# A change to a kernel

A Trainium2 kernel in Tile. Each change is traced through the code before it is run; then its result is given, and at the end why.

## The inputs

From the reference program:

~~~python
kernel_name = 'mk_conv_seq_d2_conv_nhwc64_547b87'
~~~

The reference program's inputs, by name, type and shape:

~~~text
x: float32 [8, 32, 32, 64]
L0_conv_W_curv: float32 [64, 64]
L0_conv_b_curv: float32 [64]
L0_conv_fn_gamma: float32 [64]
L0_conv_fn_beta: float32 [64]
L0_conv_W_det: float32 [64, 64]
L0_conv_b_det: float32 [64]
L0_conv_dw1: float32 [3, 3, 1, 64]
L0_conv_dw2: float32 [3, 3, 1, 64]
L0_conv_bn_gamma: float32 [64]
L0_conv_bn_beta: float32 [64]
L0_conv_W_coeff: float32 [128, 4]
L0_conv_b_coeff: float32 [4]
L0_conv_generators: float32 [4, 64, 64]
L0_conv_W_geo: float32 [384, 64]
L0_conv_b_geo: float32 [64]
L0_conv_W_hol: float32 [3, 64]
L0_conv_b_hol: float32 [64]
L0_conv_W_gate: float32 [64, 64]
L0_conv_b_gate: float32 [64]
L0_conv_layer_scale: float32 [64]
L1_conv_W_curv: float32 [64, 64]
L1_conv_b_curv: float32 [64]
L1_conv_fn_gamma: float32 [64]
L1_conv_fn_beta: float32 [64]
L1_conv_W_det: float32 [64, 64]
L1_conv_b_det: float32 [64]
L1_conv_dw1: float32 [3, 3, 1, 64]
L1_conv_dw2: float32 [3, 3, 1, 64]
L1_conv_bn_gamma: float32 [64]
L1_conv_bn_beta: float32 [64]
L1_conv_W_coeff: float32 [128, 4]
L1_conv_b_coeff: float32 [4]
L1_conv_generators: float32 [4, 64, 64]
L1_conv_W_geo: float32 [384, 64]
L1_conv_b_geo: float32 [64]
L1_conv_W_hol: float32 [3, 64]
L1_conv_b_hol: float32 [64]
L1_conv_W_gate: float32 [64, 64]
L1_conv_b_gate: float32 [64]
L1_conv_layer_scale: float32 [64]
~~~

## The kernel

This version passes the check below. Lines that stand in the diff are not repeated here, as marked.

~~~python
from contextlib import ExitStack
import concourse.bass as bass
import concourse.tile as tile
from concourse import mybir
from concourse._compat import with_exitstack
F32 = mybir.dt.float32
AF = mybir.ActivationFunctionType
ALU = mybir.AluOpType
# ... lines 9 to 15 stand in the diff
EPS = 1e-6
P = 128
NW = 341
O1, O2, O3, O4 = 1, 5, 21, 85
VW = NW + 16
# ... lines 21 to 238 stand in the diff
                t[:, O3:O4].rearrange("p (a b c) -> p a b c", a=4, b=4),
                q[:, O3:O4].rearrange("p (c b a) -> p a b c", a=4, b=4),
                -1.0,
            )
# ... lines 243 to 324 stand in the diff
            b1.unsqueeze(2).to_broadcast([P, 8, 4, 4]),
            ALU.mult,
        )
        v2 = v[:, 0:8, O2:O3]
        tt(v2, a2, b2, ALU.add)
        tt(v2, v2, t2.rearrange("p j a b -> p j (a b)"), ALU.add)
        v3 = v[:, 0:8, O3:O4]
        tt(
            v3.rearrange("p j (a b) -> p j a b", a=4),
            a1.unsqueeze(3).to_broadcast([P, 8, 4, 16]),
# ... lines 335 to 341 stand in the diff
            b1.unsqueeze(2).to_broadcast([P, 8, 16, 4]),
            ALU.mult,
        )
        tt(v3, v3, t3.rearrange("p (j c) -> p j c", j=8), ALU.add)
        tt(
            v[:, 0:8, O4:NW].rearrange("p j (a b) -> p j a b", a=16),
            a2.unsqueeze(3).to_broadcast([P, 8, 16, 16]),
# ... lines 349 to 370 stand in the diff
        if mi == 0:
            nc.vector.scalar_tensor_tensor(
# ... lines 373 to 498 stand in the diff
    half = np.kron(np.eye(2), np.ones((64, 64)))
    c[:, C_CEN : C_CEN + 128] = np.eye(128) - half / 64
    for q in range(4):
        for h in range(2):
            for g in range(4):
                c[32 * q + 4 * h + g, C_SEL + g * 128 + h * 64 : C_SEL + g * 128 + (h + 1) * 64] = 1.0
    for h in range(2):
        c[h * 64 : (h + 1) * 64, C_MV + h] = 1.0 / 64
        c[h * 64 : (h + 1) * 64, C_MC + h] = 0.01 / 64
        for j in range(32):
            c[h * 64 + h * 32 + j, C_IDH + j] = 1.0
    return c
def _layer(np, inputs, li):
    w = {k[len(f"L{li}_conv_") :]: np.asarray(v) for k, v in inputs.items() if k.startswith(f"L{li}_conv_")}
    geo = w["W_geo"].reshape(6, 64, 64)
    mats = [w["W_curv"], w["W_det"]] + [np.roll(w["W_det"], s, axis=1) for s in SHIFTS] + [w["W_gate"]]
    mats += list(geo) + [np.roll(geo[2 * i + 1], s, axis=0) for i, s in enumerate(SHIFTS)]
    mats += list(w["generators"]) + [g.T for g in w["generators"]]
    mats += [w["W_coeff"][:64], w["W_coeff"][64:]]
    pack = np.concatenate(mats, axis=1)
    vecs = [w["b_curv"], w["fn_gamma"], w["fn_beta"], w["b_det"]] + [np.roll(w["b_det"], s) for s in SHIFTS]
    vecs += [w[n] for n in ("bn_gamma", "bn_beta", "b_geo", "b_hol", "b_gate", "layer_scale")] + [w["W_hol"][0]]
    vec = np.concatenate(
        [np.stack(vecs, axis=1), w["dw1"].reshape(9, 64).T, w["dw2"].reshape(9, 64).T], axis=1
    )
    bco = np.zeros((P, 1), np.float32)
    for q in range(4):
        for h in range(2):
            bco[32 * q + 4 * h : 32 * q + 4 * h + 4, 0] = w["b_coeff"]
    return {"pack": pack, "vec": vec, "whol": w["W_hol"].reshape(192), "bco": bco}
def kernel(**inputs):
    import numpy as _np
    import concourse.bacc as _bacc
    import concourse.tile as _tile
    from concourse import mybir as _mybir
    from concourse.bass_utils import run_bass_kernel_spmd as _run
    nc = _bacc.Bacc("TRN2", target_bir_lowering=False, num_devices=1)
    arrays = {}
    def given(name, a):
        a = _np.ascontiguousarray(a)
        arrays[name] = a
        return nc.dram_tensor(name, a.shape, _mybir.dt.from_np(a.dtype), kind="ExternalInput").ap()
    x = given("in_x", _np.asarray(inputs["x"]).reshape(B * S, D))
    consts = given("in_const", _constants(_np))
    layers = [_layer(_np, inputs, li) for li in range(2)]
    args = [[given(f"in_{n}{li}", w[n]) for li, w in enumerate(layers)] for n in ("pack", "vec", "whol", "bco")]
    out = nc.dram_tensor("out_0", (B * S, D), _mybir.dt.float32, kind="ExternalOutput").ap()
    with _tile.TileContext(nc) as tc:
        conv_seq_kernel(tc, x, consts, *args, out)
    r = _run(nc, [arrays], core_ids=[0])
    return _np.asarray(r.results[0]["out_0"]).reshape(B, HH, WW, D)
~~~

## The check

Each version is built for the chip and then run in the instruction-level simulator with its race detector on. The run must end, and the outputs must be finite and agree with the reference within bounds. A version can fail by a data race, a semaphore race, a deadlock, NaN or inf, wrong values, a read of memory that it has not written, or a refusal by the build. The simulator fills memory that was never written with NaN and refuses most reads of bytes that still belong to an earlier tile. Tile gives a tile its slot at its first write; tiles of one tag take their slots in the order in which the code first writes them, while other ready work may be reordered; a deadlock over slots is found when the kernel is built.

## Change 1, to the kernel above

~~~diff
--- before.py
+++ after.py
@@ -9,7 +9,6 @@
 B, HH, WW, D = 8, 32, 32, 64
 S = HH * WW
 NB = B // 2
-NCH = 8
 CH = 512
 G = 4
 SHIFTS = (1, 2, 4)
@@ -21,218 +20,234 @@
 MT = ((0, 128), (128, 128), (256, 85))
 M_GEO, M_GEOR, M_GN, M_GT, M_END = 6, 12, 15, 19, 23
 NRAW = M_END * 64 + 8
-B_CURV, B_DET, B_R, B_GATE, B_GEO, B_G, B_END = 0, 1, 2, 5, 6, 9, 13
+B_CURV, B_DET, B_R, B_GATE, B_GEO, B_G, B_END = 0, 1, 2, 5, 6, 10, 14
 (V_BCURV, V_GAMMA, V_BETA, V_BDET, V_BR, V_BNG, V_BNB, V_BGEO, V_BHOL, V_BGATE, V_LS, V_WH0) = (
     0, 1, 2, 3, 4, 7, 8, 9, 10, 11, 12, 13)
 V_DW1, V_DW2, V_END = 14, 23, 32
 C_ID, C_CEN, C_SEL, C_MV, C_MC, C_IDH, C_END = 0, 128, 256, 768, 770, 772, 804
+K_MV, K_MC, K_IDH, K_END = 256, 258, 260, 292
 @with_exitstack
 def conv_seq_kernel(ctx: ExitStack, tc: tile.TileContext, x, consts, packs, vecs, whols, bcoefs, out):
     nc = tc.nc
     keep = ctx.enter_context(tc.tile_pool(name="keep", bufs=1))
     lay = ctx.enter_context(tc.tile_pool(name="lay", bufs=2))
-    big = ctx.enter_context(tc.tile_pool(name="big", bufs=2))
     work = ctx.enter_context(tc.tile_pool(name="work", bufs=2))
+    dram = ctx.enter_context(tc.tile_pool(name="dram", bufs=2, space=bass.MemoryType.DRAM))
     ps = ctx.enter_context(tc.tile_pool(name="ps", bufs=5, space=bass.MemoryType.PSUM))
     acc = ctx.enter_context(tc.tile_pool(name="acc", bufs=3, space=bass.MemoryType.PSUM))
     counter = [0]
     def name(s):
         counter[0] += 1
         return f"{s}_{counter[0]}"
-    def bank():
-        return ps.tile([P, CH], F32, tag="ps", name=name("ps"))
-    def small(n=CH):
-        return work.tile([P, n], F32, tag="small", name=name("small"), bufs=6)
-    def wide():
-        return work.tile([P, G, CH], F32, tag="wide", name=name("wide"))
-    cst = keep.tile([P, C_END], F32, tag="cst", name="cst")
-    nc.sync.dma_start(cst, consts)
+    def bank(s="ps"):
+        return ps.tile([P, CH], F32, tag="ps", name=name(s))
+    def small(s):
+        return work.tile([P, CH], F32, tag="small", name=name(s), bufs=12)
+    def wide(s):
+        return work.tile([P, G, CH], F32, tag="wide", name=name(s), bufs=4)
+    cst = keep.tile([P, K_END], F32, tag="cst", name="cst")
+    nc.sync.dma_start(cst[:, 0:256], consts[:, 0:256])
+    nc.scalar.dma_start(cst[:, 256:K_END], consts[:, C_MV:C_END])
     ident = cst[:, C_ID : C_ID + 128]
     center = cst[:, C_CEN : C_CEN + 128]
     eps_t = keep.tile([P, 1], F32, tag="eps", name="eps_t")
     nc.vector.memset(eps_t, EPS)
-    X = keep.tile([P, NCH * CH], F32, tag="X", name="X")
-    XN = keep.tile([P, NB, HH + 2, WW + 2], F32, tag="XN", name="XN")
-    Y1 = keep.tile([P, NB, HH + 2, WW + 2], F32, tag="Y1", name="Y1")
-    GEO = keep.tile([P, NCH * CH], F32, tag="GEO", name="GEO")
-    C8 = keep.tile([P, S], F32, tag="C8", name="C8")
-    for t in (XN, Y1):
-        nc.gpsimd.memset(t[:, :, 0, :], 0.0)
-        nc.gpsimd.memset(t[:, :, HH + 1, :], 0.0)
-        nc.gpsimd.memset(t[:, :, 1 : HH + 1, 0], 0.0)
-        nc.gpsimd.memset(t[:, :, 1 : HH + 1, WW + 1], 0.0)
-    def cols(k):
-        return slice(k * CH, (k + 1) * CH)
-    def rows(t, k):
-        r = 1 + (k % 2) * 16
-        return t[:, k // 2, r : r + 16, 1 : WW + 1]
-    def rows128(t, k, n):
-        r = 1 + (k % 2) * 16 + 4 * n
-        return t[:, k // 2, r : r + 4, 1 : WW + 1]
+    mv = keep.tile([P, 2, 32], F32, tag="mv", name="mv")
+    nc.vector.memset(mv, 0.0)
+    sel = keep.tile([P, 4, 128], F32, tag="sel", name="sel")
+    nc.vector.memset(sel, 0.0)
+    for i in range(4):
+        nc.scalar.dma_start(sel[32 * i : 32 * i + 32, i, :], consts[32 * i : 32 * i + 32, C_SEL : C_SEL + 128])
+    for i in range(2):
+        nc.vector.tensor_copy(mv[:, i, 0:8:4], cst[:, K_MV + 2 * i : K_MV + 2 * i + 2])
+    X = keep.tile([P, NB * S], F32, tag="X", name="X")
+    XNs = [keep.tile([P, HH + 2, WW + 2], F32, tag=f"XN{i}", name=f"XN{i}") for i in range(2)]
+    Y1s = [keep.tile([P, HH + 2, WW + 2], F32, tag=f"Y{i}", name=f"Y{i}") for i in range(2)]
+    for t in XNs + Y1s:
+        nc.gpsimd.memset(t[:, 0, :], 0.0)
+        nc.gpsimd.memset(t[:, HH + 1, :], 0.0)
+        nc.gpsimd.memset(t[:, 1 : HH + 1, 0], 0.0)
+        nc.gpsimd.memset(t[:, 1 : HH + 1, WW + 1], 0.0)
+    def cols(q, c):
+        return X[:, q * S + c * CH : q * S + (c + 1) * CH]
+    def rows(t, c):
+        return t[:, 1 + c * 16 : 17 + c * 16, 1 : WW + 1]
     def img(ap):
         return ap.rearrange("p (r w) -> p r w", w=WW)
-    xr = x.rearrange("(h c p n) d -> c p h n d", h=2, c=NCH, p=P)
-    outr = out.rearrange("(h c p n) d -> c p h (n d)", h=2, c=NCH, p=P)
-    def load_chunk(k):
-        xin = work.tile([P, 4, 2, 64], F32, tag="small", name=name("xin"), bufs=6)
-        for h in range(2):
-            nc.sync.dma_start(xin[:, :, h, :], xr[k, :, h])
+    xr = x.rearrange("(h c p n) d -> c p h n d", h=2, c=2 * NB, p=P)
+    outr = out.rearrange("(h c p n) d -> c p h (n d)", h=2, c=2 * NB, p=P)
+    def load_chunk(q, c):
+        xin = work.tile([P, 4, 2, 64], F32, tag="small", name=name("xin"), bufs=12)
+        for h in range(2):
+            (nc.sync, nc.scalar)[h].dma_start(xin[:, :, h, :], xr[2 * q + c, :, h])
         pt = bank()
         for n in range(4):
             nc.tensor.transpose(pt[:, n * 128 : (n + 1) * 128], xin[:, n].rearrange("p h d -> p (h d)"), ident)
         nc.vector.tensor_copy(
-            X[:, cols(k)].rearrange("p (t n) -> p n t", n=4), pt.rearrange("p (n t) -> p n t", n=4)
+            cols(q, c).rearrange("p (t n) -> p n t", n=4), pt.rearrange("p (n t) -> p n t", n=4)
         )
-    def store_chunk(k):
+    def store_chunk(q, c):
         pt = bank()
-        xv = X[:, cols(k)].rearrange("p (t n) -> p n t", n=4)
+        xv = cols(q, c).rearrange("p (t n) -> p n t", n=4)
         for n in range(4):
             nc.tensor.transpose(pt[:, n * 128 : (n + 1) * 128], xv[:, n, :], ident)
-        yo = work.tile([P, 2, 256], F32, tag="small", name=name("yo"), bufs=6)
-        pv = pt.rearrange("p (n h d) -> p h n d", n=4, h=2)
-        yv = yo.rearrange("p h (n d) -> p h n d", n=4)
-        nc.scalar.copy(yv[:, 0], pv[:, 0])
-        nc.vector.tensor_copy(yv[:, 1], pv[:, 1])
-        nc.sync.dma_start(outr[k], yo)
+        yo = work.tile([P, 2, 256], F32, tag="small", name=name("yo"), bufs=12)
+        nc.scalar.copy(yo.rearrange("p h (n d) -> p h n d", n=4), pt.rearrange("p (n h d) -> p h n d", n=4, h=2))
+        nc.sync.dma_start(outr[2 * q + c], yo)
     class Layer:
         pass
     def prepare(li):
         L = Layer()
-        raw = work.tile([P, NRAW], F32, tag="cbc", name=f"raw{li}")
+        rawt = wide(f"raw{li}")
+        raw = rawt.rearrange("p g n -> p (g n)")[:, 0:NRAW]
         vec = lay.tile([P, V_END], F32, tag="vec", name=f"vec{li}")
+        rolled = small(f"rolled{li}")[:, 0:384].rearrange("p (s t d) -> p s t d", s=3, t=2)
         for h in range(2):
             nc.sync.dma_start(raw[h * 64 : (h + 1) * 64, :], packs[li])
             nc.scalar.dma_start(vec[h * 64 : (h + 1) * 64, :], vecs[li])
+            for i, s in enumerate(SHIFTS):
+                g = packs[li][:, (M_GEO + 2 * i) * 64 : (M_GEO + 2 * i + 2) * 64].rearrange("p (t d) -> p t d", t=2)
+                nc.scalar.dma_start(rolled[h * 64 : h * 64 + 64 - s, i], g[s:64])
+                nc.scalar.dma_start(rolled[h * 64 + 64 - s : (h + 1) * 64, i], g[0:s])
         wh = lay.tile([P, 192], F32, tag="wh", name=f"wh{li}")
         nc.scalar.dma_start(wh, whols[li].partition_broadcast(P))
-        bco = lay.tile([P, 1], F32, tag="bco", name=f"bco{li}")
-        nc.scalar.dma_start(bco, bcoefs[li])
+        bco = lay.tile([8, 1], F32, tag="bco", name=f"bco{li}")
+        nc.scalar.dma_start(bco, bcoefs[li][0:8])
         m = raw[:, 0 : M_END * 64].rearrange("p (m d) -> p m d", d=64)
-        bd = lay.tile([P, B_END, 128], F32, tag="bd", name=f"bd{li}")
-        nc.gpsimd.memset(bd, 0.0)
+        bd = lay.tile([P, B_END, 64], F32, tag="bd", name=f"bd{li}")
+        tt = nc.vector.tensor_tensor
+        nc.scalar.copy(bd[:, B_CURV : B_DET + 1], m[:, 0:2])
+        nc.scalar.copy(bd[:, B_GATE], m[:, 5])
+        tt(bd[:, B_R : B_R + 3], m[:, 2:5], m[:, 1:2].to_broadcast([P, 3, 64]), ALU.add)
         geo = m[:, M_GEO : M_GEO + 6].rearrange("p (s t) d -> p t s d", t=2)
-        gdiff = work.tile([P, 3, 64], F32, tag="small", name=name("gdiff"), bufs=6)
-        nc.vector.tensor_sub(gdiff, geo[:, 1], m[:, M_GEOR : M_GEOR + 3])
-        ga = work.tile([P, G, 64], F32, tag="small", name=name("ga"), bufs=6)
-        nc.vector.tensor_sub(ga, m[:, M_GT : M_GT + G], m[:, M_GN : M_GN + G])
-        co = lay.tile([P, 2, 8], F32, tag="co", name=f"co{li}")
-        nc.vector.memset(co, 0.0)
-        for h in range(2):
-            r, c = slice(h * 64, (h + 1) * 64), slice(h * 64, (h + 1) * 64)
-            nc.scalar.copy(bd[r, 0:B_GEO, c], m[r, 0:6])
-            nc.vector.tensor_add(bd[r, B_GEO : B_GEO + 3, c], geo[r, 0], gdiff[r])
-            nc.vector.tensor_scalar_mul(bd[r, B_G : B_G + G, c], ga[r], 0.1)
-            nc.scalar.copy(co[r, 0, 4 * h : 4 * h + 4], raw[r, M_END * 64 : M_END * 64 + 4])
-            nc.vector.tensor_scalar_mul(
-                co[r, 1, 4 * h : 4 * h + 4], raw[r, M_END * 64 + 4 : M_END * 64 + 8], 0.1
-            )
+        kk = small("kk")[:, 0:192].rearrange("p (s d) -> p s d", s=3)
+        kr = small("kr")[:, 0:192].rearrange("p (s d) -> p s d", s=3)
+        tt(kk, geo[:, 1], m[:, M_GEOR : M_GEOR + 3], ALU.subtract)
+        tt(kk, kk, geo[:, 0], ALU.add)
+        tt(kr, rolled[:, :, 1], geo[:, 1], ALU.subtract)
+        tt(kr, kr, rolled[:, :, 0], ALU.add)
+        nc.vector.tensor_scalar_mul(bd[:, B_GEO : B_GEO + 3], kk, 0.5)
+        tt(kr, kr, kk, ALU.add)
+        tt(kr[:, 0], kr[:, 0], kr[:, 1], ALU.add)
+        tt(kr[:, 0], kr[:, 0], kr[:, 2], ALU.add)
+        nc.vector.tensor_scalar_mul(bd[:, B_GEO + 3], kr[:, 0], -0.5)
+        ga = small("ga")[:, 0:256].rearrange("p (g d) -> p g d", g=G)
+        tt(ga, m[:, M_GT : M_GT + G], m[:, M_GN : M_GN + G], ALU.subtract)
+        nc.vector.tensor_scalar_mul(bd[:, B_G : B_G + G], ga, 0.1)
         gw = lay.tile([P, G, 64], F32, tag="gw", name=f"gw{li}")
         nc.vector.tensor_scalar_mul(gw, ga, -0.1)
+        co = lay.tile([P, 3, 8], F32, tag="co", name=f"co{li}")
+        nc.vector.memset(co, 0.0)
+        for h in range(2):
+            r = slice(h * 64, (h + 1) * 64)
+            for f in range(2):
+                o = 4 * (h ^ f)
+                nc.scalar.copy(co[r, f, o : o + 4], raw[r, M_END * 64 : M_END * 64 + 4])
+            nc.vector.tensor_scalar_mul(
+                co[r, 2, 4 * h : 4 * h + 4], raw[r, M_END * 64 + 4 : M_END * 64 + 8], 0.1
+            )
+        br = lay.tile([P, 3], F32, tag="br", name=f"br{li}")
+        tt(br, vec[:, V_BR : V_BR + 3], vec[:, V_BDET : V_BDET + 1].to_broadcast([P, 3]), ALU.add)
         dw2 = lay.tile([P, 9], F32, tag="dw2", name=f"dw2_{li}")
         nc.vector.tensor_scalar_mul(dw2, vec[:, V_DW2 : V_DW2 + 9], vec[:, V_BNG : V_BNG + 1])
         hbc = lay.tile([P, 1], F32, tag="hbc", name=f"hbc{li}")
-        nc.vector.tensor_add(hbc, vec[:, V_BHOL : V_BHOL + 1], vec[:, V_BGEO : V_BGEO + 1])
-        nc.vector.tensor_add(hbc, hbc, vec[:, V_WH0 : V_WH0 + 1])
+        tt(hbc, vec[:, V_BHOL : V_BHOL + 1], vec[:, V_BGEO : V_BGEO + 1], ALU.add)
+        tt(hbc, hbc, vec[:, V_WH0 : V_WH0 + 1], ALU.add)
         nc.vector.tensor_scalar_mul(wh, wh, 1.0 / (S * D))
-        L.vec, L.wh, L.bco, L.bd, L.co, L.gw, L.dw2, L.hbc = vec, wh, bco, bd, co, gw, dw2, hbc
+        wh4 = lay.tile([P, 64], F32, tag="wh4", name=f"wh4_{li}")
+        nc.vector.tensor_scalar_mul(wh4, wh[:, 64:128], 0.5)
+        L.vec, L.wh, L.wh4, L.bco, L.bd, L.co, L.gw, L.dw2, L.hbc, L.br = vec, wh, wh4, bco, bd, co, gw, dw2, hbc, br
         return L
     def v1(L, i):
         return L.vec[:, i : i + 1]
-    def w(L, i):
-        return L.bd[:, i, :]
-    def stats_chunk(L, k, st):
-        pc = bank()
-        nc.tensor.matmul(pc, w(L, B_CURV), X[:, cols(k)], start=True, stop=True)
-        nc.scalar.activation(rows(Y1, k), img(pc), AF.Tanh, bias=v1(L, V_BCURV))
-        px = bank()
-        nc.tensor.matmul(px, center, X[:, cols(k)], start=True, stop=True)
-        nc.vector.tensor_copy(rows(XN, k), img(px))
-        sq = small()
-        nc.scalar.activation(sq, px, AF.Square)
-        t2 = small()
-        nc.gpsimd.tensor_mul(img(t2), rows(Y1, k), rows(Y1, k))
-        for n in range(4):
-            c = (4 * k + n) * 2
-            nc.tensor.matmul(
-                st[:, c : c + 2], sq[:, n * 128 : (n + 1) * 128], cst[:, C_MV : C_MV + 2], start=True, stop=True
-            )
-            nc.tensor.matmul(
-                st[:, 64 + c : 66 + c], t2[:, n * 128 : (n + 1) * 128], cst[:, C_MC : C_MC + 2], start=True, stop=True
-            )
-    def rden_all(st):
-        sq = work.tile([P, 128], F32, tag="rd", name=name("rd"))
-        nc.scalar.activation(sq, st[:, 0:128], AF.Sqrt, bias=eps_t)
-        r = work.tile([P, 64], F32, tag="rr", name=name("rr"))
-        nc.vector.scalar_tensor_tensor(r, sq[:, 64:128], 1.0, sq[:, 0:64], ALU.add, ALU.mult)
-        nc.vector.reciprocal(r, r)
-        return r
+    def halves(specs):
+        first = True
+        for h in range(2):
+            for o, wt, mov, flip, start, stop in specs:
+                r = slice(h * 64, (h + 1) * 64)
+                t = (h ^ flip) * 64
+                ins = nc.tensor.matmul(o[t : t + 64], wt[r], mov[r], start=start, stop=stop)
+                if not first:
+                    tc.keep_in_program_order(ins)
+                first = False
     def words(L):
         gw, bd = L.gw, L.bd
-        w2 = work.tile([64, 16, 64], F32, tag="w2", name=name("w2"), bufs=1)
+        w2 = wide("w2").rearrange("p g n -> p (g n)")[:, 0:1024].rearrange("p (w d) -> p w d", d=64)
         for a0 in (0, 2):
             p2 = bank()
             for a in (a0, a0 + 1):
-                nc.tensor.matmul(
-                    p2[0:64, (a - a0) * 256 : (a - a0 + 1) * 256],
-                    bd[0:64, B_G + a, 0:64],
-                    gw[0:64].rearrange("p g d -> p (g d)"),
-                    start=True,
-                    stop=True,
-                )
-            nc.vector.tensor_copy(
-                w2[:, a0 * 4 : a0 * 4 + 8, :].rearrange("p w d -> p (w d)"), p2[0:64, :]
-            )
-        T8 = work.tile([P, 3, NW], F32, tag="T8", name=name("T8"), bufs=1)
+                halves([(p2[:, (a - a0) * 256 : (a - a0 + 1) * 256], bd[:, B_G + a], gw.rearrange("p g d -> p (g d)"),
+                         0, True, True)])
+            nc.vector.tensor_copy(w2[:, a0 * 4 : a0 * 4 + 8, :].rearrange("p w d -> p (w d)"), p2)
+            yield
         pq = [acc.tile([P, CH], F32, tag="acc", name=name("pq")) for _ in MT]
-        def evacuate(i, dst, src):
-            if i % 2:
+        evacuated = [0]
+        def evacuate(dst, src):
+            evacuated[0] += 1
+            if evacuated[0] % 2:
                 nc.scalar.copy(dst, src)
             else:
                 nc.vector.tensor_copy(dst, src)
-        for h2 in range(2):
-            W = big.tile([P, 16, NW], F32, tag="big", name=name("W"))
+        for quarter in range(4):
+            W = work.tile([P, 8, NW], F32, tag="v", name=name("W"))
             def js(jh):
-                j0 = jh * 32 + h2 * 16
-                return slice(j0, j0 + 16)
-            nc.gpsimd.tensor_copy(W[:, :, 0], cst[:, C_IDH + h2 * 16 : C_IDH + h2 * 16 + 16])
+                j0 = jh * 32 + quarter * 8
+                return slice(j0, j0 + 8)
+            nc.gpsimd.tensor_copy(W[:, :, 0], cst[:, K_IDH + quarter * 8 : K_IDH + quarter * 8 + 8])
             for jh in range(2):
                 r = slice(jh * 64, (jh + 1) * 64)
                 nc.gpsimd.tensor_copy(W[r, :, O1:O2], gw[r, :, js(jh)].rearrange("p g j -> p j g"))
             def product(dst, lefts, right):
                 n = right.shape[1]
-                pw = bank()
-                for jh in range(2):
-                    for i, left in enumerate(lefts):
-                        nc.tensor.matmul(
-                            pw[jh * 64 : (jh + 1) * 64, i * n * 16 : (i + 1) * n * 16],
-                            left,
-                            right[:, :, js(jh)],
-                            start=True,
-                            stop=True,
-                        )
-                nw = n * len(lefts)
-                evacuate(dst // 32, W[:, :, dst : dst + nw], pw[:, 0 : nw * 16].rearrange("p (w j) -> p j w", j=16))
-            letters = [bd[0:64, B_G + a, 0:64] for a in range(G)]
-            product(O2, letters, gw[0:64])
-            for a in (0, 2):
-                product(O3 + 16 * a, letters[a : a + 2], w2)
-            for ab in range(0, 16, 2):
-                lefts = [w2[:, (i % 4) * 4 + i // 4, :] for i in (ab, ab + 1)]
+                half = len(lefts) // 2
+                pws = [bank(), bank()]
+                for i in range(half):
+                    for rt in range(2):
+                        left = lefts[rt * half + i]
+                        r = slice(rt * 64, (rt + 1) * 64)
+                        for jh in range(2):
+                            nc.tensor.matmul(
+                                pws[rt][jh * 64 : (jh + 1) * 64, i * n * 8 : (i + 1) * n * 8],
+                                left[r],
+                                right[r, :, js(jh)],
+                                start=True,
+                                stop=True,
+                            )
+                nw = n * half
+                for rt in range(2):
+                    evacuate(
+                        W[:, :, dst + rt * nw : dst + (rt + 1) * nw],
+                        pws[rt][:, 0 : nw * 8].rearrange("p (w j) -> p j w", j=8),
+                    )
+            letters = [bd[:, B_G + a] for a in range(G)]
+            product(O2, letters, gw)
+            product(O3, letters, w2)
+            yield
+            for ab in range(0, 16, 8):
+                lefts = [w2[:, (i % 4) * 4 + i // 4, :] for i in range(ab, ab + 8)]
                 product(O4 + 16 * ab, lefts, w2)
+                yield
             for mi, (m0, mn) in enumerate(MT):
-                for j in range(16):
+                for j in range(8):
                     nc.tensor.matmul(
-                        pq[mi][0:mn, 0:NW],
+                        pq[mi][0:mn, m0:NW],
                         W[:, j, m0 : m0 + mn],
-                        W[:, j, :],
-                        start=(h2 == 0 and j == 0),
-                        stop=(h2 == 1 and j == 15),
+                        W[:, j, m0:NW],
+                        start=(quarter == 0 and j == 0),
+                        stop=(quarter == 3 and j == 7),
                     )
+            yield
+        for mi, mj in ((0, 1), (0, 2), (1, 2)):
+            (m0, mn), (n0, nn) = MT[mi], MT[mj]
+            t = small("mirror")
+            evacuate(t[0:mn, 0:nn], pq[mi][0:mn, n0 : n0 + nn])
+            nc.tensor.transpose(pq[mj][0:nn, m0 : m0 + mn], t[0:mn, 0:nn], ident[0:mn, 0:mn])
+        T8 = lay.tile([P, 3, NW], F32, tag="T8", name=name("T8"))
         for mi, (m0, mn) in enumerate(MT):
             q, t = pq[mi][0:mn], T8[0:mn, mi]
-            nc.scalar.copy(t[:, 0:1], q[:, 0:1])
+            nc.vector.tensor_copy(t[:, 0:1], q[:, 0:1])
             nc.vector.tensor_scalar_mul(t[:, O1:O2], q[:, O1:O2], -1.0)
-            nc.scalar.copy(
+            nc.vector.tensor_copy(
                 t[:, O2:O3].rearrange("p (a b) -> p a b", a=4), q[:, O2:O3].rearrange("p (b a) -> p a b", a=4)
             )
             nc.vector.tensor_scalar_mul(
@@ -243,82 +258,172 @@
             tv = t[:, O4:NW].rearrange("p (a b c d) -> p a b c d", a=4, b=4, c=4)
             qv = q[:, O4:NW].rearrange("p (d c b a) -> p a b c d", a=4, b=4, c=4)
             for a in range(4):
-                evacuate(a, tv[:, a], qv[:, a])
-        return T8
-    def mid_chunk(L, k, rden):
-        pr = bank()
-        for n in range(4):
-            c = (4 * k + n) * 2
+                nc.scalar.copy(tv[:, a], qv[:, a])
+        L.T8 = T8
+        yield
+    class Unit:
+        pass
+    def normalise(U):
+        L, q, XN = U.L, U.q, U.XN
+        st = bank("st")
+        U.cv = []
+        for c in range(2):
+            xk = cols(q, c)
+            pc = bank()
+            halves([(pc, L.bd[:, B_CURV], xk, 0, True, True)])
+            cv = small("cv")
+            nc.scalar.activation(cv, pc, AF.Tanh, bias=v1(L, V_BCURV))
+            U.cv.append(cv)
+            px = bank()
+            nc.tensor.matmul(px, center, xk, start=True, stop=True)
+            sq = small("sq")
+            nc.scalar.activation(sq, px, AF.Square)
+            nc.scalar.copy(rows(XN, c), img(px))
+            t2 = small("t2")
+            nc.gpsimd.tensor_mul(t2, cv, cv)
+            for i in range(4):
+                n = slice(i * 128, (i + 1) * 128)
+                nc.tensor.matmul(
+                    st[32 * i : 32 * i + 32, c * 128 : (c + 1) * 128], mv[:, 0], sq[:, n], start=True, stop=True
+                )
+            for i in range(4):
+                n = slice(i * 128, (i + 1) * 128)
+                nc.tensor.matmul(
+                    st[32 * i : 32 * i + 32, 256 + c * 128 : 256 + (c + 1) * 128], mv[:, 1], t2[:, n],
+                    start=True, stop=True,
+                )
+            yield
+        dev = small("dev")
+        nc.scalar.activation(dev, st, AF.Sqrt, bias=eps_t)
+        rden = work.tile([P, 256], F32, tag="rden", name=name("rden"), bufs=2)
+        nc.vector.scalar_tensor_tensor(rden, dev[:, 256:512], 1.0, dev[:, 0:256], ALU.add, ALU.mult)
+        nc.vector.reciprocal(rden, rden)
+        for c in range(2):
+            pr = bank()
+            for i in range(4):
+                nc.tensor.matmul(
+                    pr[:, i * 128 : (i + 1) * 128], sel[:, i], rden[:, c * 128 : (c + 1) * 128], start=True, stop=True
+                )
+            xn = rows(XN, c)
+            nc.vector.tensor_mul(xn, xn, img(pr))
+            nc.scalar.activation(xn, xn, AF.Identity, bias=v1(L, V_BETA), scale=v1(L, V_GAMMA))
+        yield
+    def features(U):
+        L, q, XN = U.L, U.q, U.XN
+        C8 = work.tile([8, S + 8], F32, tag="C8", name=name("C8"), bufs=1)
+        xn = [rows(XN, c) for c in range(2)]
+        pd = [bank(), bank()]
+        halves([(pd[c], L.bd[:, B_DET], xn[c], c, True, True) for c in range(2)])
+        sq = []
+        for c in range(2):
+            det = small("det")
+            nc.scalar.activation(det, pd[c], AF.Identity, bias=v1(L, V_BDET))
+            sq.append(wide("sq"))
+            nc.scalar.activation(sq[c][:, 3], pd[c], AF.Square, bias=v1(L, V_BDET))
+            p8 = bank()
+            o8 = p8[0:8, :]
+            nc.tensor.matmul(o8, L.co[:, c], det, start=True, stop=False)
+            nc.tensor.matmul(o8, L.co[:, 2], U.cv[c], start=False, stop=True)
+            nc.scalar.activation(C8[:, c * CH : (c + 1) * CH], o8, AF.Tanh, bias=L.bco)
+        yield
+        nc.vector.tensor_copy(C8[:, S : S + 8], C8[:, 0:8])
+        cd = dram.tile([2, G, S], F32, tag="cd", name=name("cd"), bufs=4)
+        nc.sync.dma_start(cd.rearrange("h g s -> (h g) s"), C8[:, 0:S])
+        U.cb = []
+        for c, f in ((0, 0), (1, 1), (1, 0)):
+            cb = work.tile([P, G, CH], F32, tag="cb", name=name("cb"), bufs=4)
             for h in range(2):
-                nc.tensor.matmul(
-                    pr[h * 64 : (h + 1) * 64, n * 128 : (n + 1) * 128],
-                    rden[:, c + h : c + h + 1].to_broadcast([P, 64]),
-                    ident,
-                    start=True,
-                    stop=True,
+                nc.sync.dma_start(
+                    cb[h * 64 : (h + 1) * 64], cd[h ^ f, :, c * CH : (c + 1) * CH].partition_broadcast(64)
                 )
-        xn = rows(XN, k)
-        nc.vector.tensor_mul(xn, xn, img(pr))
-        nc.vector.tensor_scalar(xn, xn, v1(L, V_GAMMA), v1(L, V_BETA), ALU.mult, ALU.add)
-        pd = bank()
-        nc.tensor.matmul(pd, w(L, B_DET), xn, start=True, stop=True)
-        det = small()
-        nc.scalar.activation(det, pd, AF.Identity, bias=v1(L, V_BDET))
-        q = k // 2
-        p8 = bank()
-        o8 = p8[32 * q : 32 * q + 8, :]
-        nc.tensor.matmul(o8, L.co[:, 0, :], det, start=True, stop=False)
-        nc.tensor.matmul(o8, L.co[:, 1, :], rows(Y1, k), start=False, stop=True)
-        nc.scalar.activation(
-            C8[32 * q : 32 * q + 8, (k % 2) * CH : (k % 2 + 1) * CH],
-            o8,
-            AF.Tanh,
-            bias=L.bco[32 * q : 32 * q + 8],
-        )
-        pp = wide()
+            U.cb.append(cb)
+        pt = bank()
+        for j in range(11):
+            nc.tensor.transpose(pt[:, j * 8 : j * 8 + 8], C8[:, j : j + 1017 : 8], ident[0:8, 0:8])
+        ct = work.tile([P, 11, 8], F32, tag="ct", name=name("ct"), bufs=2)
+        nc.vector.tensor_copy(ct.rearrange("p j c -> p (j c)"), pt[:, 0:88])
+        u1 = work.tile([P, 10, 8], F32, tag="u1", name=name("u1"), bufs=2)
+        nc.vector.tensor_add(u1, ct[:, 0:10], ct[:, 1:11])
+        U.ct, U.u1 = ct, u1
+        yield
         for i in range(3):
-            pr = bank()
-            nc.tensor.matmul(pr, w(L, B_R + i), xn, start=True, stop=True)
-            nc.vector.scalar_tensor_tensor(pp[:, i], pr, v1(L, V_BR + i), det, ALU.add, ALU.mult)
-        pg = bank()
-        for i in range(3):
-            nc.tensor.matmul(pg, w(L, B_GEO + i), pp[:, i], start=(i == 0), stop=(i == 2))
-        nc.scalar.copy(GEO[:, cols(k)], pg)
-    def bring_coefficients():
-        ct = work.tile([P, 16, B, G], F32, tag="ct", name=name("ct"), bufs=1)
-        for q in range(NB):
-            pt = bank()
-            cv = C8[32 * q : 32 * q + 8, :].rearrange("p (t j) -> p j t", j=8)
-            for j in range(8):
-                nc.tensor.transpose(
-                    pt[:, j * 8 : j * 8 + 8], cv[:, j, :], ident[32 * q : 32 * q + 8, 32 * q : 32 * q + 8]
-                )
-            nc.vector.tensor_copy(
-                ct[:, 0:8].rearrange("p j (h q) g -> p q j h g", h=2)[:, q],
-                pt[:, 0:64].rearrange("p (j h g) -> p j h g", j=8, h=2),
+            pr = [bank(), bank()]
+            halves([(pr[c], L.bd[:, B_R + i], xn[c], c, True, True) for c in range(2)])
+            for c in range(2):
+                nc.scalar.activation(sq[c][:, i], pr[c], AF.Square, bias=L.br[:, i : i + 1])
+            yield
+        pg = [bank(), bank()]
+        for i in range(4):
+            halves([(pg[c], L.bd[:, B_GEO + i], sq[c][:, i], c, i == 0, i == 3) for c in range(2)])
+        U.geo = []
+        for c in range(2):
+            geo = work.tile([P, CH], F32, tag="GEO", name=name("GEO"), bufs=4)
+            nc.scalar.copy(geo, pg[c])
+            U.geo.append(geo)
+        U.geo[1] = exchanged(U.geo[1], "geof")
+        yield
+    def convolve(U):
+        L, XN, Y1 = U.L, U.XN, U.Y1
+        def tap(t, i):
+            return t[:, i // 3 : i // 3 + HH, i % 3 : i % 3 + WW]
+        xi, yi = XN[:, 1 : HH + 1, 1 : WW + 1], Y1[:, 1 : HH + 1, 1 : WW + 1]
+        nc.vector.tensor_scalar_mul(yi, tap(XN, 0), v1(L, V_DW1))
+        yield
+        for i in range(1, 9):
+            nc.vector.scalar_tensor_tensor(yi, tap(XN, i), v1(L, V_DW1 + i), yi, ALU.mult, ALU.add)
+            yield
+        nc.scalar.activation(xi, xi, AF.Identity, bias=v1(L, V_BNB), scale=-1.0)
+        for i in range(9):
+            nc.vector.scalar_tensor_tensor(xi, tap(Y1, i), L.dw2[:, i : i + 1], xi, ALU.mult, ALU.add)
+            yield
+    def exchanged(src, s):
+        t = small(s)
+        d = t if len(src.shape) == 2 else img(t)
+        for h in range(2):
+            nc.sync.dma_start(d[h * 64 : (h + 1) * 64], src[(1 - h) * 64 : (2 - h) * 64])
+        return t
+    def spread(cb, xk):
+        u = wide("u")
+        if len(xk.shape) == 2:
+            nc.vector.tensor_mul(u, cb, xk.unsqueeze(1).to_broadcast([P, G, CH]))
+        else:
+            nc.vector.tensor_mul(
+                u.rearrange("p g (r w) -> p g r w", w=WW),
+                cb.rearrange("p g (r w) -> p g r w", w=WW),
+                xk.unsqueeze(1).to_broadcast([P, G, CH // WW, WW]),
             )
-        nc.sync.dma_start(ct[0 : P - 1, 8:16], ct[1:P, 0:8])
-        nc.sync.dma_start(ct[P - 1 : P, 8:16], ct[0:1, 0:8])
-        u1 = work.tile([P, 10, B, G], F32, tag="u1", name=name("u1"), bufs=1)
-        nc.vector.tensor_add(u1, ct[:, 0:10], ct[:, 1:11])
-        return ct, u1
-    def word_coefficients(b, ct, u1):
+        return u
+    def apply(L, us, flips, more=()):
+        pa = [bank(), bank()]
+        for g in range(G):
+            halves([(pa[c], L.bd[:, B_G + g], us[c][:, g], flips[c], g == 0, g == G - 1 and not more)
+                    for c in range(2)])
+        for i, pair in enumerate(more):
+            halves([(pa[c], ident_on_halves, pair[c][0], pair[c][1], False, i == len(more) - 1) for c in range(2)])
+        return pa
+    idh = keep.tile([P, 64], F32, tag="idh", name="idh")
+    for h in range(2):
+        r = slice(h * 64, (h + 1) * 64)
+        nc.vector.tensor_copy(idh[r], ident[r, r])
+    ident_on_halves = idh
+    def word_coefficients(U, b):
+        ct, u1 = U.ct, U.u1
+        bs = slice(4 * b, 4 * b + 4)
         tt = nc.vector.tensor_tensor
         u2 = work.tile([P, 10, 4, 4], F32, tag="u2", name=name("u2"))
         tt(
             u2,
-            ct[:, 0:10, b, :].unsqueeze(3).to_broadcast([P, 10, 4, 4]),
-            ct[:, 1:11, b, :].unsqueeze(2).to_broadcast([P, 10, 4, 4]),
+            ct[:, 0:10, bs].unsqueeze(3).to_broadcast([P, 10, 4, 4]),
+            ct[:, 1:11, bs].unsqueeze(2).to_broadcast([P, 10, 4, 4]),
             ALU.mult,
         )
         u2f = u2.rearrange("p j a b -> p j (a b)")
-        v = big.tile([P, 12, VW], F32, tag="big", name=name("v"))
+        v = work.tile([P, 8, NW], F32, tag="v", name=name("v"))
         nc.gpsimd.memset(v[:, 0:8, 0:1], 1.0)
-        a1, b1 = u1[:, 0:8, b, :], u1[:, 2:10, b, :]
+        a1, b1 = u1[:, 0:8, bs], u1[:, 2:10, bs]
         a2, b2 = u2f[:, 0:8], u2f[:, 2:10]
         tt(v[:, 0:8, O1:O2], a1, b1, ALU.add)
-        tmp = small()
-        t2 = tmp[:, 0:128].rearrange("p (j a b) -> p j a b", j=8, a=4)
+        t2 = small("t2v")[:, 0:128].rearrange("p (j a b) -> p j a b", j=8, a=4)
         tt(
             t2,
             a1.unsqueeze(3).to_broadcast([P, 8, 4, 4]),
@@ -335,7 +440,7 @@
             b2.unsqueeze(2).to_broadcast([P, 8, 4, 16]),
             ALU.mult,
         )
-        t3 = small()
+        t3 = small("t3v")
         tt(
             t3.rearrange("p (j a b) -> p j a b", j=8, b=4),
             a2.unsqueeze(3).to_broadcast([P, 8, 16, 4]),
@@ -349,22 +454,20 @@
             b2.unsqueeze(2).to_broadcast([P, 8, 16, 16]),
             ALU.mult,
         )
-        nc.scalar.copy(v[:, 0:8, NW:VW], a2)
-        nc.sync.dma_start(v[0 : P - 1, 8:12, :], v[1:P, 0:4, :])
-        nc.scalar.dma_start(v[P - 1 : P, 8:12, :], v[0:1, 0:4, :])
-        return v
-    def correlate(v, mi):
+        pv = work.tile([P, 4, VW], F32, tag="pv", name=name("pv"))
+        for a, z, a_from in ((0, 112, 1), (112, P - 1, 113), (P - 1, P, 0)):
+            nc.sync.dma_start(pv[a:z, :, 0:NW], v[a_from : a_from + z - a, 0:4])
+        tt(pv[:, :, NW:VW], a2[:, 0:4], a2[:, 4:8], ALU.add)
+        tt(pv[:, :, 0:NW], pv[:, :, 0:NW], v[:, 0:4], ALU.add)
+        return v, pv
+    def correlate(U, b, v, pv, mi):
         m0, mn = MT[mi]
         n = VW if mi == 0 else NW
         pc = acc.tile([P, CH], F32, tag="acc", name=name("pc"))
-        for j in range(8):
-            nc.tensor.matmul(
-                pc[0:mn, 0:n], v[:, j, m0 : m0 + mn], v[:, j + 4, 0:n], start=(j == 0), stop=(j == 7)
-            )
-        return pc
-    def contract(b, mi, pc, T8, R, R2):
-        mn = MT[mi][1]
-        dump = small()
+        for j in range(4):
+            nc.tensor.matmul(pc[0:mn, 0:n], v[:, 4 + j, m0 : m0 + mn], pv[:, j, 0:n], start=(j == 0), stop=(j == 3))
+        T8, R, R2, RC = U.L.T8, U.R, U.R2, U.RC
+        dump = small("dump")
         nc.vector.scalar_tensor_tensor(
             dump[0:mn, 0:NW], pc[0:mn, 0:NW], 1.0, T8[0:mn, mi], ALU.mult, ALU.mult, accum_out=R[0:mn, mi, b : b + 1]
         )
@@ -373,126 +476,112 @@
                 dump[0:1, NW:VW], pc[0:1, NW:VW], 1.0, T8[0:1, 0, O2:O3], ALU.mult, ALU.mult,
                 accum_out=R2[0:1, b : b + 1],
             )
-    def conv_steps(L):
-        steps = []
-        def tap(t, bb, i):
-            return t[:, bb, i // 3 : i // 3 + HH, i % 3 : i % 3 + WW]
-        def inner(t, bb):
-            return t[:, bb, 1 : HH + 1, 1 : WW + 1]
-        def first(bb):
-            nc.vector.tensor_scalar_mul(inner(Y1, bb), tap(XN, bb, 0), v1(L, V_DW1))
-        def one(bb, i):
-            nc.vector.scalar_tensor_tensor(
-                inner(Y1, bb), tap(XN, bb, i), v1(L, V_DW1 + i), inner(Y1, bb), ALU.mult, ALU.add
-            )
-            if i == 8:
-                nc.scalar.activation(inner(XN, bb), inner(XN, bb), AF.Identity, bias=v1(L, V_BNB), scale=-1.0)
-        def two(bb, i):
-            nc.vector.scalar_tensor_tensor(
-                inner(XN, bb), tap(Y1, bb, i), L.dw2[:, i : i + 1], inner(XN, bb), ALU.mult, ALU.add
-            )
-        for bb in range(NB):
-            steps.append(lambda bb=bb: first(bb))
-            steps += [lambda bb=bb, i=i: one(bb, i) for i in range(1, 9)]
-            steps += [lambda bb=bb, i=i: two(bb, i) for i in range(9)]
-        return steps
-    def broadcast_coefficient(k, g):
-        q = k // 2
-        pb = bank()
-        nc.tensor.matmul(
-            pb,
-            cst[32 * q : 32 * q + 8, C_SEL + g * 128 : C_SEL + (g + 1) * 128],
-            C8[32 * q : 32 * q + 8, (k % 2) * CH : (k % 2 + 1) * CH],
-            start=True,
-            stop=True,
-        )
-        return pb
-    def apply_generators(L, u):
-        pa = bank()
-        for g in range(G):
-            nc.tensor.matmul(pa, w(L, B_G + g), u[:, g], start=(g == 0), stop=(g == G - 1))
-        return pa
-    def skip_and_traces(L, T8, ct, u1):
-        R = work.tile([P, 3, B], F32, tag="R", name=name("R"), bufs=1)
-        nc.vector.memset(R, 0.0)
-        R2 = work.tile([1, B], F32, tag="R2", name=name("R2"), bufs=1)
-        conv = conv_steps(L)
-        waiting = []
-        v = None
-        for i in range(NCH + 1):
-            before, v = v, None
-            if i < NCH:
-                v = word_coefficients(i, ct, u1)
-                cbc = work.tile([P, G, CH], F32, tag="cbc", name=name("cbc"))
-                for g in range(G):
-                    nc.scalar.copy(cbc[:, g], broadcast_coefficient(i, g))
-            for it in range(3):
-                if i < NCH:
-                    xk = X[:, cols(i)]
-                    u = wide()
-                    nc.vector.tensor_mul(u, cbc, xk.unsqueeze(1).to_broadcast([P, G, CH]))
-                    pa = apply_generators(L, u)
-                if before is not None:
-                    pc = correlate(before, it)
-                    waiting.append((i - 1, it, pc))
-                for step in conv[:3]:
-                    step()
-                conv = conv[3:]
-                if i < NCH:
-                    nc.vector.scalar_tensor_tensor(xk, pa, -0.1, xk, ALU.mult, ALU.add)
-                while len(waiting) > (1 if i < NCH else 0):
-                    b, mi, pc = waiting.pop(0)
-                    contract(b, mi, pc, T8, R, R2)
-        return R, R2
-    def hol_bias(L, R, R2):
+        nc.vector.tensor_mul(RC[0:mn, mi, b : b + 1], pc[0:mn, 0:1], T8[0:mn, mi, 0:1])
+    def hol_bias(U):
+        L, R, R2, RC = U.L, U.R, U.R2, U.RC
         ph = bank()
         for h in range(2):
-            o = ph[h * 64 : (h + 1) * 64, 0:NB]
-            bs = slice(h * NB, (h + 1) * NB)
-            nc.tensor.matmul(o, L.wh[:, 128:192], R[:, 0, bs], start=True, stop=False)
-            nc.tensor.matmul(o, L.wh[:, 128:192], R[:, 1, bs], start=False, stop=False)
-            nc.tensor.matmul(o, L.wh[:, 128:192], R[:, 2, bs], start=False, stop=False)
-            nc.tensor.matmul(o, L.wh[0:1, 64:128], R[0:1, 0, bs], start=False, stop=False)
+            o = ph[h * 64 : (h + 1) * 64, 0:1]
+            bs = slice(h, h + 1)
+            for mi, (m0, mn) in enumerate(MT):
+                nc.tensor.matmul(o, L.wh[0:mn, 128:192], R[0:mn, mi, bs], start=(mi == 0), stop=False)
+                nc.tensor.matmul(o, L.wh4[0:mn], RC[0:mn, mi, bs], start=False, stop=False)
+            nc.tensor.matmul(o, L.wh4[0:1], R[0:1, 0, bs], start=False, stop=False)
             nc.tensor.matmul(o, L.wh[0:1, 0:64], R2[0:1, bs], start=False, stop=True)
-        hb = work.tile([P, NB], F32, tag="hb", name=name("hb"), bufs=1)
-        nc.vector.tensor_scalar(hb, ph[:, 0:NB], L.hbc, None, ALU.add)
+        hb = work.tile([P, 1], F32, tag="hb", name=name("hb"))
+        nc.vector.tensor_scalar(hb, ph[:, 0:1], L.hbc, None, ALU.add)
         return hb
-    def last_chunk(L, k, hb):
-        cx = rows(XN, k)
-        both = small()
-        nc.gpsimd.tensor_add(img(both), cx, img(GEO[:, cols(k)]))
-        u = wide()
-        for g in range(G):
-            nc.vector.tensor_mul(img(u[:, g]), img(broadcast_coefficient(k, g)), cx)
-        pa = apply_generators(L, u)
-        stream = small()
-        nc.vector.scalar_tensor_tensor(stream, pa, hb[:, k // 2 : k // 2 + 1], both, ALU.add, ALU.add)
-        pg = bank()
-        nc.tensor.matmul(pg, w(L, B_GATE), stream, start=True, stop=True)
-        gate = small()
-        nc.scalar.activation(gate, pg, AF.Sigmoid, bias=v1(L, V_BGATE))
-        nc.vector.scalar_tensor_tensor(gate, gate, v1(L, V_LS), stream, ALU.mult, ALU.mult)
-        nc.gpsimd.tensor_add(X[:, cols(k)], X[:, cols(k)], gate)
-    for k in range(NCH):
-        load_chunk(k)
-    L = prepare(0)
-    for li in range(2):
-        st = bank()
-        for k in range(NCH):
-            stats_chunk(L, k, st)
-        rden = rden_all(st)
-        T8 = words(L)
-        after = prepare(1) if li == 0 else None
-        for k in range(NCH):
-            mid_chunk(L, k, rden)
-        ct, u1 = bring_coefficients()
-        R, R2 = skip_and_traces(L, T8, ct, u1)
-        hb = hol_bias(L, R, R2)
-        for k in range(NCH):
-            last_chunk(L, k, hb)
-            if li == 1:
-                store_chunk(k)
-        L = after
+    def advance(U):
+        L, q, XN = U.L, U.q, U.XN
+        U.R = work.tile([P, 3, 2], F32, tag="R", name=name("R"))
+        U.R2 = work.tile([1, 2], F32, tag="R2", name=name("R2"))
+        U.RC = work.tile([P, 3, 2], F32, tag="RC", name=name("RC"))
+        cba, cbf, cbn = U.cb
+        xs = [cols(q, c) for c in range(2)]
+        xf = exchanged(xs[1], "xf")
+        pa = apply(L, [spread(cba, xs[0]), spread(cbf, xf)], (0, 1))
+        yield
+        v0 = word_coefficients(U, 0)
+        yield
+        y1 = [small("y1"), small("y1")]
+        us = []
+        for c, cb in enumerate((cba, cbn)):
+            us.append(spread(cb, pa[c]))
+            nc.scalar.mul(y1[c], pa[c], 300.0)
+        y1[1] = exchanged(y1[1], "y1f")
+        pa = apply(L, us, (0, 1))
+        yield
+        v1_ = word_coefficients(U, 1)
+        for mi in range(3):
+            correlate(U, 0, *v0, mi)
+        yield
+        y2 = [small("y2"), small("y2")]
+        us = []
+        for c, cb in enumerate((cba, cbf)):
+            us.append(spread(cb, pa[c]))
+            nc.scalar.mul(y2[c], pa[c], -30.0)
+        pa = apply(L, us, (0, 1), more=([(y2[0], 0), (y2[1], 1)], [(y1[0], 0), (y1[1], 1)]))
+        yield
+        for mi in range(3):
+            correlate(U, 1, *v1_, mi)
+        cx = [rows(XN, c) for c in range(2)]
+        cf = exchanged(cx[1], "cf")
+        yield
+        for c in range(2):
+            nc.vector.scalar_tensor_tensor(xs[c], pa[c], -0.001, xs[c], ALU.mult, ALU.add)
+        hb = hol_bias(U)
+        yield
+        us = [spread(cba, cx[0]), spread(cbf, cf)]
+        pa = apply(L, us, (0, 1), more=([(cx[0], 0), (cf, 1)], [(U.geo[0], 0), (U.geo[1], 1)]))
+        yield
+        for c in range(2):
+            stream = small("stream")
+            nc.scalar.activation(stream, pa[c], AF.Identity, bias=hb)
+            pg = bank()
+            halves([(pg, L.bd[:, B_GATE], stream, 0, True, True)])
+            gate = small("gate")
+            nc.scalar.activation(gate, pg, AF.Sigmoid, bias=v1(L, V_BGATE))
+            nc.vector.scalar_tensor_tensor(gate, gate, v1(L, V_LS), stream, ALU.mult, ALU.mult)
+            nc.gpsimd.tensor_add(xs[c], xs[c], gate)
+            yield
+        if U.last:
+            for c in range(2):
+                store_chunk(q, c)
+        yield
+    def weave(main, side, ratio):
+        for _ in main:
+            for _ in range(ratio):
+                if next(side, 0) == 0:
+                    pass
+        for _ in side:
+            pass
+    def chain(*gs):
+        for g in gs:
+            yield from g
+    units = []
+    for n in range(2 * NB):
+        U = Unit()
+        U.n, U.q, U.last, U.XN, U.Y1 = n, n % NB, n >= NB, XNs[n % 2], Y1s[n % 2]
+        units.append(U)
+    def begin(U):
+        return chain(normalise(U), features(U), convolve(U))
+    load_chunk(0, 0)
+    load_chunk(0, 1)
+    Ls = [prepare(0)]
+    for q in range(1, NB):
+        load_chunk(q, 0)
+        load_chunk(q, 1)
+    Ls.append(prepare(1))
+    for U in units:
+        U.L = Ls[U.n // NB]
+    weave(begin(units[0]), words(Ls[0]), 1)
+    for n, U in enumerate(units):
+        sides = []
+        if n + 1 < len(units):
+            sides.append(begin(units[n + 1]))
+        if n == 1:
+            sides.append(words(Ls[1]))
+        weave(advance(U), chain(*sides), 3)
 def _constants(np):
     c = np.zeros((P, C_END), np.float32)
     c[:, C_ID : C_ID + 128] = np.eye(128)
~~~

### Trace

1. Hunks in order.
- Constants: `NCH` goes; `B_G, B_END = 10, 14`; `K_*` index a 292-column `cst`.
- Setup: pool `big` goes, DRAM pool `dram` comes; `small` has bufs 12, `wide` bufs 4; new `mv`, `sel`, `XNs`, `Y1s`.
- `load_chunk`, `store_chunk`: indexed by (q, c).
- `prepare`: `bd` is [P,14,64]; new `rolled`, `kk`, `kr`, `br`, `wh4`; `co` is [P,3,8].
- `halves`: K=64 matmuls on row tiles 0 and 64.
- `words`: a generator, `W` under tag "v", upper triangle of `pq` plus mirror transposes.
- New `normalise`, `features`, `convolve`, `exchanged`, `spread`, `apply`.
- `word_coefficients`, `correlate`, `hol_bias`: `pv`, `RC`, four matmuls for eight; the memset of `R` goes.
- `advance`, `weave`, `units`: eight units interleaved.

2. SBUF bytes per partition.
- keep: cst 1184 (padded), eps 32, mv 256, sel 2048, X 16384, four planes 4×4640 = 18560, idh 256: 38720.
- lay, one buffer: vec 128, wh 768, bco 32, bd 3584, gw 1024, co 96, br 32, dw2 64, hbc 32, wh4 256, T8 4096 = 10112; twice: 20224.
- work: small 24576, wide 32768, v 2×10912 = 21824, rden 2048, C8 4128, cb 32768, ct 704, u1 640, GEO 8192, u2 1280, pv 2×5728 = 11456, R, R2, RC, hb 256: 140640.
- Sum 199584, about 13 KB under the roughly 208 KiB usable. PSUM is 5+3 = 8 banks.

3. Written bytes. `sel[32i:32i+32, i]` takes `consts[.., C_SEL:C_SEL+128]`: row 32i gives ones on columns 0..63, row 32i+4 on 64..127. `mv[:, i, 0:8:4]` puts the half means in columns 0 and 4, matching. `st` is written in four quadrants at columns c·128 and 256+c·128, all 512, before `dev` reads it. `R[0:mn]`, `RC[0:mn]` are read only on 0:mn in `hol_bias`, so the lost memset is covered. `C8[:, j : j+1017 : 8]` has 128 elements; j=10 ends at 1026, inside the copied tail 1024..1031. `pv` rows 0..111, 112..126, 127 come from v rows 1..112, 113..127, 0.

4. Do two row tiles write one bank at once? The Trainium skill, PSUM — Partial Sum Buffer, states that different row tiles may not access the same bank at the same time, and measures the error for the same bank × quadrant.
- Paired calls, `[(pd[c], ..., c, True, True) for c in range(2)]`: order is pd0[0:64] row 0, pd1[64:128] row 0, pd0[64:128] row 64, pd1[0:64] row 64. Each bank gets both row tiles, on disjoint quadrants.
- Single calls, `halves([(pc, L.bd[:, B_CURV], xk, 0, True, True)])`: pc[0:64] from row 0 then pc[64:128] from row 64, back to back, one bank, disjoint quadrants.
- In accumulation chains (`pg`, `pa`) `t = (h ^ flip) * 64` with fixed flips (0,1), and `more` repeats them, so each quadrant is always written by one row tile.
- `product` gives each row tile its own bank, `pws[rt]`.
The bank × quadrant form is never met; only a whole-bank reading of the rule catches these. What `tc.keep_in_program_order` adds the Trainium skill does not say; queue order alone is not completion.

5. Accumulation bits. In `apply`, `start` is g==0, once per (bank, half), so no group clears another's quadrants. `ph` halves start at mi==0 on separate quadrants. The mirror transposes into `pq[mj][0:nn, m0:m0+mn]` come after the groups stopped; clearing bits leaves data. `pq[1]` gets 0:128 by mirror, 128:341 by matmul; `pq[2]` gets 0:128, 128:256, 256:341 on 85 rows. (1,2) reads `pq[1][:, 256:341]`, matmul data.

6. Slots of "ps" (5). `advance` yields at Y1..Y10. `pa` pairs live over Y1–Y2, Y3–Y4, Y5–Y6, Y7 none, Y8. Side work at three steps per yield: `st` lives over normalise steps 1–3, all inside Y1; with `pa` that is 3, leaving 2 for pc, px, pr, which free through side readers. features steps 4–9 fall at Y2, Y3, each pair read within its step. At Y2, `pa` 2 + `pd` 2 + `p8` = 5; `pd[c]` frees on ScalarE reads needing no new bank. `product` needs 2. No cycle.

7. Other slots.
- "acc" (3): begin has 3+6+19 = 28 steps over 10 yields × 3 = 30. For n=1 `words(Ls[1])` gives its two `w2` steps in the loop, and `pq` is created in the drain, after all `pc` of unit 1. Unit 2's `pc` follow the `T8` copies.
- "v" (2): v0, v1 are released by `correlate`; `W` follows likewise.
- "wide" (4): `sq[0..1]` live from Y2 (step 4) to step 9 in Y3; the spreads after Y2 take two more, making 4, and their `apply` needs 2 banks while old `pa` holds 2 until read. Side banks are free by then. In the first weave `w2` + two `sq` = 3, raws being released by `prepare`.
- "cb" (4): the next unit's first tile takes the fourth slot, the second waits for `cbn`, read right after Y2, the third for `cba`/`cbf`, last read before Y8. Its DMA is written at Y2 on `nc.sync`, ahead of `y1f`, `pv`, `cf` DMAs that those last reads need. In code order this would be a cycle; it is open only because other ready work may be reordered, and no "cb" tile is written between. `U.cb[2]` is first read in the next `advance`.
- GEO (4): two per unit, geo[1] freed by `exchanged`. "small": long-lived cv 2, geof 2, y1 2–3, y2 2, cf 1, at most about 10 of 12.
- XN parity: unit n+1 uses the other plane; unit n+2 begins after `advance(n)`. Unit 4 normalises q=0 after `advance(0)`.

8. Values.
- Skip: A² appears as `pa` of `spread(pa)`; the sum is A³x − 30A²x + 300Ax, times −0.001: x − 0.3Ax + 0.03A²x − 0.001A³x = (1 − 0.1A)³x. Layout for c=1: `xf` flipped with `cbf`, flip gives normal; `cbn`, flip gives flipped; `cbf`, flip gives normal; y2[1] and exchanged y1[1] are flipped and flip back.
- Geo: det·r = ½((det+r)² − det² − r²); kk·0.5 on (det+r)², and −0.5·Σ(kk + rolled kk) on det². `kr` = roll(geo0) + roll(geo1) − geo1 equals kk rolled back by s, since `GEOR` = roll(geo1, s); this fits `W_det` rolled by s on axis 1. Flipped `pr[1]`, then flip c again, gives normal `pg[1]`; `co[:,1]` undoes the flipped det.
- Correlation: Σ v[4+j]·(v[j] + v_next[j]) merges both halves, valid when `T8` pairs words symmetrically enough; `RC` with `wh4` averages row and column terms, and `pv[NW:VW]` sums a2 over all eight. The `RC` term enters with weight 0.5 and `R[0:1]` with 0.5. Equivalence depends on the reference's trace identity, which is not printed.

9. Weighing. No unwritten read, space overrun or certain slot cycle appeared, and the checked algebra holds. Remaining risks, in order met: the third "cb" DMA waiting on the sync queue (build deadlock if not reordered); both row tiles writing one bank in `halves`; the folded correlation. The riskiest access is the single-spec `halves`, closed at bank × quadrant level by `t = (h ^ flip) * 64`, which keeps the row tiles on disjoint quadrants. A pass is forecast, with a bank-level race as the main alternative.

Verdict before the run: it passes the check (chance of passing: 57 in 100).

### Result

The version passed the check. It also gave the right result on a Trainium2 chip.

## Why change 1 passed

A near version failed with a data race:

~~~text
PsumBankConflict: PSUM bank conflict (core 0): PE WRITE(ps_188_1185) and the earlier PE WRITE(ps_188_1185) both use PSUM bank 0, partitions 0-31, and nothing orders them: the earlier instruction is PE instruction #549 and engine PE is only synchronized with PE instructions through #519. PSUM collision: two Tensor Engine matmuls from different row tiles (stationary operands at SBUF partitions 64 and 0, tiling mode 64x64) write the same PSUM bank quadrant (partitions 0-63 and 0-63) without ordering. The PE array runs different row tiles of one tiling mode concurrently; on trn2 this is NRT error 1004 (PSUM_COLLISION) at 4 or more fp32 columns per matmul and silently wrong sums at 1-2 columns.
[cut]
~~~

From that version to this one:

~~~diff
--- before.py
+++ after.py
@@ -356,8 +356,10 @@
         for i in range(4):
             halves([(pg[c], L.bd[:, B_GEO + i], sq[c][:, i], c, i == 0, i == 3) for c in range(2)])
-        GEO = work.tile([P, 2, CH], F32, tag="GEO", name=name("GEO"), bufs=2)
+        U.geo = []
         for c in range(2):
-            nc.scalar.copy(GEO[:, c], pg[c])
-        U.GEO = GEO
+            geo = work.tile([P, CH], F32, tag="GEO", name=name("GEO"), bufs=4)
+            nc.scalar.copy(geo, pg[c])
+            U.geo.append(geo)
+        U.geo[1] = exchanged(U.geo[1], "geof")
         yield
     def convolve(U):
@@ -507,4 +509,5 @@
             us.append(spread(cb, pa[c]))
             nc.scalar.mul(y1[c], pa[c], 300.0)
+        y1[1] = exchanged(y1[1], "y1f")
         pa = apply(L, us, (0, 1))
         yield
@@ -518,5 +521,5 @@
             us.append(spread(cb, pa[c]))
             nc.scalar.mul(y2[c], pa[c], -30.0)
-        pa = apply(L, us, (0, 1), more=([(y2[0], 0), (y2[1], 1)], [(y1[0], 0), (y1[1], 0)]))
+        pa = apply(L, us, (0, 1), more=([(y2[0], 0), (y2[1], 1)], [(y1[0], 0), (y1[1], 1)]))
         yield
         for mi in range(3):
@@ -530,5 +533,5 @@
         yield
         us = [spread(cba, cx[0]), spread(cbf, cf)]
-        pa = apply(L, us, (0, 1), more=([(cx[0], 0), (cf, 1)], [(U.GEO[:, 0], 0), (U.GEO[:, 1], 0)]))
+        pa = apply(L, us, (0, 1), more=([(cx[0], 0), (cf, 1)], [(U.geo[0], 0), (U.geo[1], 1)]))
         yield
         for c in range(2):
~~~

The deciding rule comes from the message: two matmuls from different row tiles of one tiling mode may not write the same PSUM bank quadrant unordered.

In `halves`, row tile `h` writes `o[t : t + 64]` with `t = (h ^ flip) * 64`. `apply` accumulates into `pa[1]` with flip 1, so row tile 64 writes partitions 0-63 and row tile 0 writes 64-127. Every later matmul into `pa[1]` must keep flip 1.

The near version passed `(y1[1], 0)` and `(U.GEO[:, 1], 0)`, which sends row tile 0 into partitions 0-63 behind row tile 64. That matches the message: stationary operands at 64 and 0, partitions 0-63 twice. The message does not name the call; the `y1` pair is likely, being written first.

`halves` and `apply` stand unchanged here. They are protected by `(y1[1], 1)` and `(U.geo[1], 1)`, and the `exchanged` calls for "y1f" and "geof" swap the data halves first so the values stay right.

The Trainium skill, PSUM — Partial Sum Buffer, quotes AWS as barring different row tiles from a whole bank, which is wider than the message. Its measurement is per bank × quadrant. This version shares banks on disjoint quadrants and gave the right result on the chip.

The trace in hindsight. Step 4 decided it: `more` repeats flips (0,1). Step 9 ranked single-spec `halves` riskiest; the near failure lay in `more`.

False steps:
- Step 6, "Y1..Y10": `advance` yields 11 times.
- Step 6, "Y7 none, Y8": the second loop pass reads `pa[1]` after the yield inside the loop, so that bank lives over Y9 too. The side steps there are `convolve`, which takes no bank.
- Step 7, "3+6+19 = 28 steps over 10 yields × 3 = 30": 3+6+18 = 27, over 33.
- Step 7, "`pq` is created in the drain": `words(Ls[1])` runs six steps inside the loop; `pq` is created at Y10 and first written at Y11, still after unit 1's last `correlate`.

Step 7's "cb" point rested on a guess about reordering, and step 8's folded correlation on the unprinted reference. The result settles the first: no deadlock; for the second it shows only values within bounds.

To carry over. When K=64 matmuls on two row tiles accumulate into one PSUM tile, list for every matmul of the chain, appended terms included, which row tile writes which partitions. Within one tiling mode, each bank quadrant must keep one row tile unless a wait or an explicit drain separates the writes.
